# A change to a kernel

A Trainium2 kernel in raw Bass. Each change is traced through the code before it is run; then its result is given, and at the end why.

## The inputs

From the reference program:

~~~python
kernel_name = 'mk_lm_tower_d1_tok_ids1024_r4_519e41'
~~~

The reference program's inputs, by name, type and shape:

~~~text
x: int32 [8, 1024]
L0_tok_emb_table: float32 [64, 179]
L0_tok_proj_w: float32 [77, 2112]
L0_tok_proj_b: float32 [77]
L0_tok_window: float32 [64]
L0_attn_Wq: float32 [256, 256]
L0_attn_bq: float32 [256]
L0_attn_Wk: float32 [256, 256]
L0_attn_bk: float32 [256]
L0_attn_Wv: float32 [256, 256]
L0_attn_bv: float32 [256]
L0_attn_Wo: float32 [256, 256]
L0_attn_bo: float32 [256]
L0_ffn_w_router: float32 [8, 256]
L0_ffn_w_gate: float32 [512, 256]
L0_ffn_w_down: float32 [8, 256, 512]
~~~

## The kernel

This version passes the check below. Parts that the changes do not touch are left out, as marked.

~~~python
import concourse.bass as bass
from concourse import mybir
from contextlib import ExitStack
F32 = mybir.dt.float32
BF16 = mybir.dt.bfloat16
I32 = mybir.dt.int32
U32 = mybir.dt.uint32
ALU = mybir.AluOpType
ACT = mybir.ActivationFunctionType
AX = mybir.AxisListType
B, T, V, D = 8, 1024, 64, 256
P = 128
NT = T // P
# ... lines 14 to 17 left out
NH, HD, HALF = 16, 16, 8
GH, NG = 4, 4
# ... lines 20 to 23 left out
SCALE = HD ** -0.5
EPS = 1e-5
STACK = 6 * HD
VW = 32
# ... lines 28 to 142 left out
def build(nc, ins, out):
# ... lines 144 to 146 left out
    with top:
        def dram(name, shape, dt):
            return nc.dram_tensor(name, shape, dt, kind="Internal").ap()
        scratch = {
            "parts": dram("parts", [B, 2, 3, HD, NH, T], BF16),
# ... lines 152 to 164 left out
def wait_for(eng, sem, value):
    if not isinstance(value, int) or value > 0:
        eng.wait_ge(sem, value)
def features(nc, scratch, keep, x_frames, pw, window, c_dft, c_ident, c_mask, c_iota):
    ctx = ExitStack()
    with ctx:
        def sb(name, shape, dt=F32):
            return ctx.enter_context(nc.sbuf_tensor(name, shape, dt))
        def sem(name):
            return ctx.enter_context(nc.semaphore(name))
# ... lines 175 to 194 left out
        loaded, consts_in, masks_kept = sem("loaded"), sem("consts_in"), sem("masks_kept")
        zero_set, zero_out = sem("zero_set"), sem("zero_out")
        ids_float, window_on = sem("ids_float"), sem("window_on")
        onehot_made, spectrum_done = sem("onehot_made"), sem("spectrum_done")
        squared, powered, mag_done = sem("squared"), sem("powered"), sem("mag_done")
        z_done, z_copied, z_turned, z_kept = sem("z_done"), sem("z_copied"), sem("z_turned"), sem("z_kept")
# ... lines 201 to 252 left out
                nc.scalar.activation(mag[:], power[:], ACT.Sqrt).then_inc(mag_done, 1)
            @block.tensor
            def _(pe):
                pe.wait_ge(window_on, 1)
                for n, (a, k) in enumerate(groups):
                    pe.wait_ge(onehot_made, n + 1)
                    if n >= 2:
                        pe.wait_ge(squared, n - 1)
                    for i in range(k):
                        mm = nc.tensor.matmul(bank[n % 2][0:V, i * W:(i + 1) * W], onehot[:, n % 2, i, :],
                                              dftw[:], start=True, stop=True)
                    mm.then_inc(spectrum_done, 1)
                pe.wait_ge(mag_done, 1)
                pe.wait_ge(consts_in, 32)
                for f in range(NFREQ):
                    mm = nc.tensor.matmul(zbank[0:DST, 0:BF], pw_sb[:, f, :], mag[:, :, f],
                                          start=(f == 0), stop=(f == NFREQ - 1))
                mm.then_inc(z_done, 1)
                pe.wait_ge(z_copied, 1)
                for b in range(B):
                    if b >= 2:
                        pe.wait_ge(z_kept, b - 1)
                    nc.tensor.transpose(tbank[b % 2][0:NFRAME, 0:DST], zT[:, b * NFRAME:(b + 1) * NFRAME],
                                        keep["ident"][0:DST, 0:DST]).then_inc(z_turned, 1)
def attention(nc, scratch, keep, x_tok, emb, pb, wq, bq, wk, bk, wv, bv, wo, bo, wr, c_interp, c_rope):
    ctx = ExitStack()
    with ctx:
        def sb(name, shape, dt=F32):
            return ctx.enter_context(nc.sbuf_tensor(name, shape, dt))
        def sem(name):
            return ctx.enter_context(nc.semaphore(name))
        def psum(name, shape):
            return ctx.enter_context(nc.psum_tensor(name, shape, F32))
        ident = keep["ident"]
        identb, mask_q, mask_k = keep["b16"][:, 0, :], keep["b16"][:, 1, :], keep["b16"][:, 2, :]
        KE = V + NFRAME + 1
        e_lhs = sb("e_lhs", [KE, T])
        ids = e_lhs[0:V, :].bitcast(I32)
        e_rhs = sb("e_rhs", [KE, D])
        iota_p = keep["iota"][:, V:V + 1]
        rope = sb("rope", [P, 2, T])
        wq_sb, wk_sb, wv_sb, wo_sb = (sb(n, [P, 2, D]) for n in ("wq_sb", "wk_sb", "wv_sb", "wo_sb"))
        wr_sb = sb("wr_sb", [P, 2, NE])
        qk_bias = sb("qk_bias", [P, 2, 2])
        bv_sb, bo_sb = sb("bv_sb", [P, D]), sb("bo_sb", [P, D])
        h = sb("h", [P, NT, D])
        hp = sb("hp", [P, NT, D])
        xn = sb("xn", [P, NT, D])
        stats = sb("stats", [P, 2, NT, 6])
        mv = sb("mv", [P, 2, NT, 2])
        var, guess, newton = (sb(n, [P, 2, NT]) for n in ("var", "guess", "newton"))
        rstd = sb("rstd", [P, 2, 2, NT])
        half_bits = sb("half_bits", [P, 2, NT], I32)
        guess_bits = sb("guess_bits", [P, 2, NT], I32)
        xnT = sb("xnT", [P, 2, T])
        qk = sb("qk", [P, 2, 2, T])
        rot = sb("rot", [P, 2, 2, T // 2])
        turned = sb("turned", [P, 2, 2, T // 2])
        parts = sb("parts_sb", [P, 2, 3, 2, T // 2], BF16)
        qs = sb("qs", [P, 2, GH, T], BF16)
        ks = sb("ks", [P, 2, GH, T], BF16)
        vals = sb("vals", [P, NT, NH, VW])
        vnext = sb("vnext", [P, NT, NH, HD])
        probs = sb("probs", [P, 2, GH, T])
        mx = sb("mx", [P, NT, GH])
        mx2 = sb("mx2", [P, NT // 2, GH])
        mparts = sb("mparts", [P, 2, GH, NT], BF16)
        mrest = sb("mrest", [P, NT, GH])
        mT = sb("mT", [2 * GH * NT, P], BF16)
        sums = sb("sums", [P, 2, 512])
        rec = sb("rec", [P, 4, GH, 1])
        attn = sb("attn", [P, NT, D])
# ... lines 325 to 331 stand in the diff
                                                    ("stats_done", "aggr_done", "rstd_done", "normed"))
        h_out, hp_in, hp_biased, h2_out, xn2_out = sem("h_out"), sem("hp_in"), sem("hp_biased"), sem("h2_out"), sem("xn2_out")
        rot_dve, rot_pool = sem("rot_dve"), sem("rot_pool")
        parts_out = [sem("q_parts_out"), sem("k_parts_out")]
        stack_in = sem("stack_in")
        st_done, exp_done, pv_done, pv_half, pv_freed = (sem("st_done"), sem("exp_done"), sem("pv_done"),
                                                         sem("pv_half"), sem("pv_freed"))
        max_joined, m_hi, m_diff, m_parts, m_rows = (
            sem("max_joined"), sem("m_hi"), sem("m_diff"), sem("m_parts"), sem("m_rows"))
        rec_done, vals_in = sem("rec_done"), sem("vals_in")
        ROT = 10
        LOADS = 6
        NTILES = NG * TILES_OF_GROUP
        N_W = 10
        block = ctx.enter_context(nc.Block())
        def wait_freed(eng, rg, use):
            act_reads, n = rg.freed(use)
            wait_for(eng, ring_freed_act if act_reads else ring_freed_dve, n)
        def take(pe, rg, use):
            n = rg.at[use]
            if n >= NB:
                wait_freed(pe, rg, rg.uses[n - NB])
            elif n == 0:
                wait_for(pe, ring_freed_act, rg.start[1])
                wait_for(pe, ring_freed_dve, rg.start[2])
            return ring[n % NB]
        def filled(eng, rg, use):
            eng.wait_ge(ring_filled, rg.filled(use))
            return ring[rg.at[use] % NB]
        def rotary(eng, ops, rg, b, i, c, buf, rot_sem, start, n):
            cols = slice(c * 512, (c + 1) * 512)
            x1, x2 = qk[:, i, 0, cols], qk[:, i, 1, cols]
            cos, sin = rope[:, 0, cols], rope[:, 1, cols]
            t1, t2, both = rot[:, buf, 0, :], rot[:, buf, 1, :], rot[:, buf]
            if n == 0:
                wait_freed(eng, rg, ("qk", 4 * i + 2 * c + 1))
            if n not in (1, 4):
                wait_for(eng, rot_sem, start + n)
            if n == 6:
                wait_for(eng, parts_out[i], 16 * (2 * b + c))
            eng.nop(nofuse=True)
            if n == 0:
                ins = ops.tensor_tensor(t1, x1, cos, ALU.mult)
            elif n == 1:
                ins = ops.tensor_tensor(t2, x2, sin, ALU.mult)
            elif n == 2:
                ins = ops.tensor_tensor(turned[:, buf, 0, :], t1, t2, ALU.subtract)
            elif n == 3:
                ins = ops.tensor_tensor(t1, x1, sin, ALU.mult)
            elif n == 4:
                ins = ops.tensor_tensor(t2, x2, cos, ALU.mult)
            elif n == 5:
                ins = ops.tensor_tensor(turned[:, buf, 1, :], t1, t2, ALU.add)
            elif n == 6:
                ins = ops.tensor_copy(parts[:, i, 0], turned[:, buf])
            elif n == 7:
                ins = ops.tensor_tensor(both, turned[:, buf], parts[:, i, 0], ALU.subtract)
            elif n == 8:
                ins = ops.tensor_copy(parts[:, i, 1], both)
            else:
                ins = ops.tensor_tensor(parts[:, i, 2], both, parts[:, i, 1], ALU.subtract)
            ins.then_inc(rot_sem, 1)
        DVE_ROT, FIRST_ROT = [(0, 0), (1, 1)], [(0, 0), (0, 1), (1, 1)]
        def turn_start(b, i, c):
            if isinstance(b, int) and b == 0:
                return (rot_pool, 0) if (i, c) == (1, 0) else (rot_dve, ROT * FIRST_ROT.index((i, c)))
            if (i, c) in ((1, 0), (0, 1)):
                return rot_pool, ROT * (2 * b - 1 + (i == 0))
            return rot_dve, ROT * (2 * b + 1 + i)
        def dve_rotary(dve, rg, b, turn, n):
            i, c = (FIRST_ROT if isinstance(b, int) and b == 0 else DVE_ROT)[turn]
# ... lines 403 to 411 left out
        def _(sp):
# ... lines 413 to 425 left out
            def stacks(b, g):
# ... lines 427 to 430 left out
                wait_for(sp, st_done, b * NTILES + (g - 1) * TILES_OF_GROUP)
                sp.nop(nofuse=True)
                for row, term, n in ((0, 0, 3), (3, 1, 2), (5, 2, 1)):
                    for i, buf in enumerate((qs, ks)):
                        terms = (slice(0, n), slice(term, term + 1))[i]
                        src = scratch["parts"][bass.ds(b, 1), i, terms, :, g * GH:(g + 1) * GH, :]
                        src = src.rearrange("o s d h t -> (o s) d h t")
                        if i == 1:
                            src = src.to_broadcast([n, HD, GH, T])
                        sp.dma_start(buf[row * HD:(row + n) * HD, g % 2, :, :], src).then_inc(stack_in, 16)
            def shift_rows(rg, g):
                wait_freed(sp, rg, ("mT", g))
                sp.dma_start(qs[STACK:STACK + 2, g % 2, :, :], mT[:]).then_inc(m_rows, 16)
            def load_hp(b):
                wait_for(sp, h2_out, 16 * b)
                sp.nop(nofuse=True)
                sp.wait_ge(h_out, 16 * (b + 1))
                sp.nop(nofuse=True)
                sp.dma_start(hp[:], rows_of("h", b)).then_inc(hp_in, 16)
            def store_h2(rg, b):
                wait_freed(sp, rg, ("wo", 3))
                sp.nop(nofuse=True)
                sp.dma_start(rows_of("h2", b), hp[:]).then_inc(h2_out, 16)
            def store_xn2(b):
                sp.wait_ge(normed[1], NT * (b + 1))
                sp.nop(nofuse=True)
                sp.dma_start(rows_of("xn2", b), xn[:]).then_inc(xn2_out, 16)
            def body(b, rg, pre, post):
                stacks(b, 1)
                if pre:
                    load_ids(rg, b + 1)
                if post:
                    load_hp(b - 1)
                if pre:
                    store_h(rg, b + 1)
                shift_rows(rg, 1)
                stacks(b, 2)
                if post:
                    store_h2(rg, b - 1)
                shift_rows(rg, 2)
                stacks(b, 3)
                if post:
                    store_xn2(b - 1)
                shift_rows(rg, 3)
                if pre:
                    stacks(b + 1, 0)
                    shift_rows(rg, NG)
            rg = Ring("pro")
            load_ids(rg, 0)
            sp.dma_start(e_lhs[V:KE, :], c_interp).then_inc(emb_in, 16)
            sp.wait_ge(set_once, 1)
            sp.dma_start(e_rhs[0:V, 0:DEMB], emb).then_inc(emb_in, 16)
            sp.dma_start(e_rhs[KE - 1:KE, DEMB:D], pb).then_inc(emb_in, 16)
            for dst, src in w_rows:
                sp.dma_start(dst, src).then_inc(weights_in, 16)
            store_h(rg, 0)
            for i, c in ((0, 0), (0, 1), (1, 0), (1, 1)):
                store_parts(sp, 0, i, c)
            stacks(0, 0)
            shift_rows(rg, NG)
            body(0, Ring("first"), True, False)
            with sp.Fori(1, B - 1) as b:
                body(b, Ring("mid", b), True, True)
            body(B - 1, Ring("last", B - 1), False, True)
            load_hp(B - 1)
            store_h2(Ring("end"), B - 1)
            store_xn2(B - 1)
            sp.wait_ge(h2_out, 16 * B)
            sp.wait_ge(xn2_out, 16 * B)
            sp.wait_ge(h_out, 16 * B)
            sp.wait_ge(m_rows, 16 * NG * B)
# ... lines 502 to 507 stand in the diff
                    wait_freed(pool, rg, ("v", 3))
                wait_for(pool, pv_done, (b - 1) * STEPS + (g + 1) * NSTEP)
                pool.nop(nofuse=True)
                nc.gpsimd.tensor_copy(vals[:, :, g * GH:(g + 1) * GH, 0:HD],
                                      vnext[:, :, g * GH:(g + 1) * GH, :]).then_inc(vals_in, 1)
            def turn(rg, b, i, c):
                for n in range(ROT):
                    rotary(pool, nc.gpsimd, rg, b, i, c, 1, *turn_start(b, i, c), n)
            def add_bias(b):
                pool.wait_ge(hp_in, 16 * (b + 1))
                nc.gpsimd.tensor_tensor(hp[:], hp[:], bo_sb[:].unsqueeze(1).to_broadcast([P, NT, D]),
                                        ALU.add).then_inc(hp_biased, 1)
            def body(b, rg, pre, post):
                if post:
                    copy_values(None, b, 3)
                    add_bias(b - 1)
                if pre:
                    turn(rg, b + 1, 1, 0)
                    copy_values(rg, b + 1, 0)
# ... lines 527 to 533 stand in the diff
            body(0, Ring("first"), True, False)
            with pool.Fori(1, B - 1) as b:
                body(b, Ring("mid", b), True, True)
            body(B - 1, Ring("last", B - 1), False, True)
            add_bias(B - 1)
        @block.scalar
        def _(act):
            def evac(rg, use, b):
                name, k = use
                src = filled(act, rg, use)[:]
                if name == "emb":
                    if k == 0:
                        wait_for(act, h_out, 16 * b)
                        wait_for(act, stats_done[0], NT * b)
                        wait_for(act, normed[0], NT * b)
                    nc.scalar.activation(h[:, 2 * k:2 * k + 2, :].rearrange("p t d -> p (t d)"), src,
                                         ACT.Copy).then_inc(ring_freed_act, 1)
                elif name == "qk":
                    i, c, half = k // 4, k // 2 % 2, k % 2
                    nc.scalar.activation(qk[:, i, half, c * 512:(c + 1) * 512], src, ACT.Identity,
                                         bias=qk_bias[:, i, half:half + 1]).then_inc(ring_freed_act, 1)
                else:
                    nc.scalar.activation(xnT[:, :, 256 * k:256 * (k + 1)], src.rearrange("p (c t) -> p c t", c=2),
                                         ACT.Copy).then_inc(ring_freed_act, 1)
            def exps(b, s, k, done):
                t = s % NSTEP
                act.wait_ge(st_done, b * NTILES + done + 1)
                if k == 0:
                    wait_for(act, pv_done, b * STEPS + s - 1)
                dst = probs[:, s % 2, k, :] if t < NSTEP - 1 else probs[:, s % 2, 2 * k:2 * k + 2, 0:512]
                src = st[done % 2][:] if t < NSTEP - 1 else st[done % 2][:].rearrange("p (h q) -> p h q", h=2)
                nc.scalar.activation(dst, src, ACT.Exp, scale=SCALE).then_inc(exp_done, 1)
            def copy_sums(b, g, half):
                if g < 0:
                    b, g = b - 1, NG - 1
                if half == 0:
                    act.wait_ge(pv_half, b * NG + g + 1)
                else:
                    act.wait_ge(pv_done, b * STEPS + (g + 1) * NSTEP)
                wait_for(act, rec_done, 2 * NG * b + 2 * g + half - 1)
                nc.scalar.activation(sums[:, half, :], pv[:], ACT.Copy).then_inc(pv_freed, 1)
            def body(b, rg, pre, post):
                done = 0
                for s in range(STEPS):
                    for k in range(TILES_OF_STEP[s % NSTEP]):
                        exps(b, s, k, done)
                        done += 1
                        if k == 1:
                            for g, half in copied_in(s, post):
                                copy_sums(b, g, half)
                        if pre and (s, k) in STORES:
                            store_parts(act, b + 1, *STORES[s, k])
                        for use in extra_uses(s, k, pre, post):
                            if by_act(use):
                                evac(rg, use, b + 1 if (s, k) in PRE_USES else b - 1)
            rg = Ring("pro")
            for name in ("emb", "xT"):
                for k in range(4):
                    evac(rg, (name, k), 0)
            act.wait_ge(weights_in, 16 * N_W)
            for k in QK_ORDER:
                evac(rg, ("qk", k), 0)
            body(0, Ring("first"), True, False)
            with act.Fori(1, B - 1) as b:
                body(b, Ring("mid", b), True, True)
            body(B - 1, Ring("last", B - 1), False, True)
            copy_sums(B, -1, 1)
            rg = Ring("end")
            for name in ("aT", "x2T"):
                for k in range(4):
                    evac(rg, (name, k), B - 1)
# ... lines 605 to 614 stand in the diff
                    nc.vector.bn_stats(stats[:, f, t, :], (h, hp)[f][:, t, :]).then_inc(stats_done[f], 1)
            def deviation(b, f):
                dve.wait_ge(stats_done[f], NT * (b + 1))
                wait_for(dve, normed[f], NT * b)
                dve.nop(nofuse=True)
                for t in range(NT):
                    nc.vector.bn_aggr(mv[:, f, t, :], stats[:, f, t, :]).then_inc(aggr_done[f], 1)
                dve.wait_ge(aggr_done[f], NT * (b + 1))
                n = 12 * b
                def step(ins):
                    ins.then_inc(rstd_done[f], 1)
                step(nc.vector.tensor_scalar(var[:, f], mv[:, f, :, 1], EPS, None, ALU.add))
                dve.wait_ge(rstd_done[f], n + 1)
                step(nc.vector.tensor_scalar(half_bits[:, f], var[:, f].bitcast(I32), 1, None, ALU.arith_shift_right))
                dve.wait_ge(rstd_done[f], n + 2)
                step(nc.vector.tensor_scalar(guess_bits[:, f], half_bits[:, f], -1.0, float(0x5F3759DF),
                                             ALU.mult, ALU.add))
                dve.wait_ge(rstd_done[f], n + 3)
                y = guess_bits[:, f].bitcast(F32)
                for r in range(3):
                    step(nc.vector.tensor_tensor(newton[:, f], y, y, ALU.mult))
                    dve.wait_ge(rstd_done[f], n + 3 * r + 4)
                    step(nc.vector.scalar_tensor_tensor(guess[:, f], newton[:, f], -0.5, var[:, f], ALU.mult, ALU.mult))
                    dve.wait_ge(rstd_done[f], n + 3 * r + 5)
                    step(nc.vector.scalar_tensor_tensor(rstd[:, f, r % 2], guess[:, f], 1.5, y, ALU.add, ALU.mult))
                    dve.wait_ge(rstd_done[f], n + 3 * r + 6)
                    y = rstd[:, f, r % 2]
            def normalise(rg, b, f, tiles):
                if tiles[0] == 0:
                    wait_for(dve, xn2_out, 16 * (b - 2 if f == 0 else b))
                    wait_for(dve, ring_filled, rg.filled(("xT", 3)) if f and ("xT", 3) in rg.at else rg.start[0])
                    dve.nop(nofuse=True)
                for t in tiles:
                    nc.vector.tensor_scalar(xn[:, t, :], (h, hp)[f][:, t, :], mv[:, f, t, 0:1], rstd[:, f, 0, t:t + 1],
                                            ALU.subtract, ALU.mult).then_inc(normed[f], 1)
            def embedding_operands(b):
                dve.wait_ge(ids_in, 16 * (b + 1))
                nc.vector.tensor_scalar(e_lhs[0:V, :], ids, iota_p[0:V], None, ALU.is_equal).then_inc(e_ready, 1)
                nc.vector.tensor_copy(e_rhs[V:V + NFRAME, DEMB:D],
                                      keep["zcat"][V:V + NFRAME, bass.ds(b, 1), :].rearrange("p b d -> p (b d)")
                                      ).then_inc(e_ready, 1)
            def maxima(rg, g, m):
                i, k0, w, heads, part = MAXB[m]
                src = filled(dve, rg, ("max", g, m))[:, 0:w * len(heads)].rearrange("p (h k) -> p h k", k=w)
                dst = mx[:, i, heads[0]:heads[-1] + 1] if part == 0 else mx2[:, i - 4, heads[0]:heads[-1] + 1]
                nc.vector.tensor_reduce(dst, src, AX.X, ALU.max).then_inc(ring_freed_dve, 1)
            def shift(rg, b, g):
                at = NG * b + g + 1
                wait_freed(dve, rg, ("max", g, len(MAXB) - 1))
                nc.vector.tensor_tensor(mx[:, 4:8, :], mx[:, 4:8, :], mx2[:], ALU.max).then_inc(max_joined, 1)
                dve.wait_ge(max_joined, at)
                nc.vector.tensor_copy(mparts[:, 0].rearrange("p h i -> p i h"), mx[:]).then_inc(m_hi, 1)
                dve.wait_ge(m_hi, at)
                nc.vector.tensor_tensor(mrest[:], mx[:], mparts[:, 0].rearrange("p h i -> p i h"),
                                        ALU.subtract).then_inc(m_diff, 1)
                dve.wait_ge(m_diff, at)
                nc.vector.tensor_copy(mparts[:, 1].rearrange("p h i -> p i h"), mrest[:]).then_inc(m_parts, 1)
                bank = filled(dve, rg, ("mT", g))
                wait_for(dve, m_rows, 16 * (NG * b + g))
                nc.vector.tensor_copy(mT[:], bank[0:64, 0:64].bitcast(BF16)).then_inc(ring_freed_dve, 1)
            def scale_half(rg, b, g, half):
                src = filled(dve, rg, ("turn", g, half))[:].rearrange("p (t h v) -> p t h v", t=4, h=GH)
                if g < 0:
                    b, g = b - 1, NG - 1
                n = rg.at[("turn", g, half)] if ("turn", g, half) in rg.at else rg.at[("turn", -1, 1)]
                wait_for(dve, ring_freed_dve, rg.start[2] + counts(rg.uses[:n])[2])
                nc.vector.reciprocal(rec[:], src[:, :, :, HD:HD + 1]).then_inc(rec_done, 1)
                dve.wait_ge(rec_done, 2 * NG * b + 2 * g + half + 1)
                dst = attn[:, 4 * half:4 * half + 4, g * GH * HD:(g + 1) * GH * HD]
                nc.vector.tensor_tensor(dst.rearrange("p t (h v) -> p t h v", h=GH), src[:, :, :, 0:HD],
                                        rec[:].to_broadcast([P, 4, GH, HD]), ALU.mult).then_inc(ring_freed_dve, 1)
            def read(rg, use, b):
                name, k = use
                bank = filled(dve, rg, use)
                if name == "v":
                    if k == 0:
                        wait_for(dve, vals_in, NG * b)
                    nc.vector.tensor_tensor(vnext[:, 2 * k:2 * k + 2], bank[:].rearrange("p (t h v) -> p t h v", t=2, h=NH),
                                            bv_sb[:].rearrange("p (h v) -> p h v", h=NH).unsqueeze(1)
                                            .to_broadcast([P, 2, NH, HD]), ALU.add).then_inc(ring_freed_dve, 1)
                elif name == "wo":
                    if k == 0:
                        dve.wait_ge(hp_biased, b + 1)
                    nc.vector.tensor_tensor(hp[:, 2 * k:2 * k + 2, :], bank[:].rearrange("p (t d) -> p t d", t=2),
                                            hp[:, 2 * k:2 * k + 2, :], ALU.add).then_inc(ring_freed_dve, 1)
                else:
                    nc.vector.tensor_copy(keep["logits"][:, bass.ds(b * NT, NT), :].rearrange("p t e -> p (t e)"),
                                          bank[:, 0:NT * NE]).then_inc(ring_freed_dve, 1)
            def between(rg, b, s, k, pre, post):
                if pre:
                    if (s, k) == (0, 3):
                        embedding_operands(b + 1)
                    if s == 2:
                        norm_stats(rg, b + 1, 0, (2 * k, 2 * k + 1))
                    if (s, k) == (4, 1):
                        deviation(b + 1, 0)
                    if s == 5:
                        normalise(rg, b + 1, 0, (2 * k, 2 * k + 1))
                    n = sum(ROTARY[t] for t in ROTARY if t < (s, k))
                    for m in range(n, n + ROTARY.get((s, k), 0)):
                        dve_rotary(dve, rg, b + 1, m // ROT, m % ROT)
                if post:
                    if s == 4:
                        norm_stats(rg, b - 1, 1, range(4 * k, 4 * k + 4))
                    if (s, k) == (5, 1):
                        deviation(b - 1, 1)
                    if s == 10:
                        normalise(rg, b - 1, 1, (2 * k, 2 * k + 1))
            def body(b, rg, pre, post):
                for s in range(STEPS):
                    for k in range(TILES_OF_STEP[s % NSTEP]):
                        g, ms = max_range(s, k, pre)
                        for m in ms:
                            maxima(rg, g, m)
                        if max_turned(s, k, pre) is not None:
                            shift(rg, b, max_turned(s, k, pre))
                        for use in extra_uses(s, k, pre, post):
                            if not by_act(use):
                                read(rg, use, b + 1 if (s, k) in PRE_USES else b - 1)
                        between(rg, b, s, k, pre, post)
                    for g, half in turns_of(s, post):
                        scale_half(rg, b, g, half)
            rg = Ring("pro")
            embedding_operands(0)
            norm_stats(rg, 0, 0, range(NT))
            deviation(0, 0)
            normalise(rg, 0, 0, range(NT))
            dve.wait_ge(weights_in, 16 * N_W)
            for n in range(ROT):
                dve_rotary(dve, rg, 0, 0, n)
            for k in range(4):
                read(rg, ("v", k), 0)
            for n in range(ROT, 3 * ROT):
                dve_rotary(dve, rg, 0, n // ROT, n % ROT)
            for m in range(len(MAXB)):
                maxima(rg, NG, m)
            shift(rg, -1, NG)
            body(0, Ring("first"), True, False)
            with dve.Fori(1, B - 1) as b:
                body(b, Ring("mid", b), True, True)
            body(B - 1, Ring("last", B - 1), False, True)
            rg = Ring("end")
            scale_half(rg, B, -1, 1)
            for k in range(4):
                read(rg, ("wo", k), B - 1)
            norm_stats(rg, B - 1, 1, range(NT))
            deviation(B - 1, 1)
            normalise(rg, B - 1, 1, range(NT))
            read(rg, ("logit", 0), B - 1)
# ... lines 764 to 770 stand in the diff
                        mm = nc.tensor.transpose(bank[:, (2 * c + u) * P:(2 * c + u + 1) * P],
                                                 src[:, 2 * k + u, c * P:(c + 1) * P], ident[:])
                return mm
            def rows_product(bank, k, w_sb):
                for u in range(2):
                    t = 2 * k + u
                    for c in range(2):
                        mm = nc.tensor.matmul(bank[:, u * D:(u + 1) * D], xnT[:, c, t * P:(t + 1) * P],
                                              w_sb[:, c, :], start=(c == 0), stop=(c == 1))
                return mm
            def extra(rg, use, b):
                name, k = use
                bank = take(pe, rg, use)
                if name == "emb":
                    if k == 0:
                        pe.wait_ge(e_ready, 2 * (b + 1))
                    for u in range(2):
                        t = 2 * k + u
                        mm = nc.tensor.matmul(bank[:, u * D:(u + 1) * D], e_lhs[:, t * P:(t + 1) * P], e_rhs[:],
                                              start=True, stop=True)
                elif name in ("xT", "x2T"):
                    pe.wait_ge(normed[0 if name == "xT" else 1], NT * b + 2 * k + 2)
                    mm = turn_rows(bank, k, xn)
                elif name == "aT":
                    if k == 0:
                        wait_freed(pe, rg, ("turn", -1, 1))
                    mm = turn_rows(bank, k, attn)
                elif name == "qk":
                    i, c, half = k // 4, k // 2 % 2, k % 2
                    if k == QK_ORDER[0]:
                        wait_freed(pe, rg, ("xT", 3))
                    for ch in range(2):
                        mm = nc.tensor.matmul(bank[:], (wq_sb, wk_sb)[i][:, ch, half * P:(half + 1) * P],
                                              xnT[:, ch, c * 512:(c + 1) * 512], start=(ch == 0), stop=(ch == 1))
                elif name == "v":
                    mm = rows_product(bank, k, wv_sb)
                elif name == "wo":
                    wait_freed(pe, rg, ("aT", k))
                    mm = rows_product(bank, k, wo_sb)
                else:
                    wait_freed(pe, rg, ("x2T", 3))
                    for t in range(NT):
                        for c in range(2):
                            mm = nc.tensor.matmul(bank[:, t * NE:(t + 1) * NE], xnT[:, c, t * P:(t + 1) * P],
                                                  wr_sb[:, c, :], start=(c == 0), stop=(c == 1))
                mm.then_inc(ring_filled, 1)
            def max_bank(rg, b, g, m):
                i, k0, w, heads, part = MAXB[m]
                bank = take(pe, rg, ("max", g, m))
                if m == 0:
                    pe.wait_ge(stack_in, 16 * LOADS * (NG * b + g + 1))
                diag = P * i if P * i >= k0 and P * (i + 1) <= k0 + w else None
                for n, h_ in enumerate(heads):
                    mm = nc.tensor.matmul(bank[:, n * w:(n + 1) * w], qs[0:STACK, g % 2, h_, P * i:P * (i + 1)],
                                          ks[0:STACK, g % 2, h_, k0:k0 + w], start=True, stop=(diag is None))
                    if diag is not None:
                        o = n * w + diag - k0
                        mm = nc.tensor.matmul(bank[:, o:o + P], identb, mask_q, start=False, stop=True)
                mm.then_inc(ring_filled, 1)
            def max_turn(rg, b, g):
                bank = take(pe, rg, ("mT", g))
                pe.wait_ge(m_parts, NG * b + g + 1)
                pe.nop(nofuse=True)
                nc.tensor.transpose(bank[0:64, 0:64].bitcast(BF16), mparts[:].rearrange("p s h i -> p (s h i)"),
                                    identb).then_inc(ring_filled, 1)
            def score_tile(b, s, k, done):
                g, t = divmod(s, NSTEP)
                if t == 0 and k == 0:
                    pe.wait_ge(m_rows, 16 * (NG * b + g + 1))
                wait_for(pe, exp_done, b * NTILES + done - 1)
                tile = st[done % 2]
                for h_ in ([k] if t < NSTEP - 1 else [2 * k, 2 * k + 1]):
                    o = 0 if t < NSTEP - 1 else 512 * (h_ % 2)
                    for (half, j, col) in HEAD_TILES[t]:
                        q0, w = piece_range(half, j)
                        diag = j // 4 == half
                        mm = nc.tensor.matmul(tile[:, o + col:o + col + w], ks[0:STACK + 2, g % 2, h_, P * j:P * (j + 1)],
                                              qs[0:STACK + 2, g % 2, h_, q0:q0 + w], start=True, stop=not diag)
                        if diag:
                            mm = nc.tensor.matmul(tile[:, o + col:o + col + P], identb, mask_k, start=False, stop=True)
                mm.then_inc(st_done, 1)
            def sum_pieces(s, half):
                g, t = divmod(s, NSTEP)
                for (hf, j, col) in PV_ORDER[t][half]:
                    q0, w = piece_range(hf, j)
                    q0 -= 512 * hf
                    first, last = (j == 0), (j == (2 if hf == 0 else 7))
                    for h_ in range(GH):
                        mm = nc.tensor.matmul(pv[32 * h_:32 * h_ + VW, q0:q0 + w],
                                              vals[:, j, g * GH + h_, :], probs[:, s % 2, h_, col:col + w],
                                              start=first, stop=last)
                return mm
            def sum_step(b, s, part):
                g, t = divmod(s, NSTEP)
                if part == 0:
                    pe.wait_ge(exp_done, b * NTILES + TILES_OF_GROUP * g + sum(TILES_OF_STEP[:t + 1]))
                    if t == 0:
                        pe.wait_ge(vals_in, NG * b + g + 1)
                        wait_for(pe, pv_freed, 2 * NG * b + 2 * g)
                    if PV_ORDER[t][0]:
                        sum_pieces(s, 0).then_inc(pv_half if t == 1 else pv_done, 1)
                elif PV_ORDER[t][1]:
                    if t == 1:
                        pe.wait_ge(pv_freed, 2 * NG * b + 2 * g + 1)
                    sum_pieces(s, 1).then_inc(pv_done, 1)
            def turn_half(rg, b, g, half):
                bank = take(pe, rg, ("turn", g, half))
                if g < 0:
                    b, g = b - 1, NG - 1
                pe.wait_ge(pv_freed, 2 * NG * b + 2 * g + half + 1)
                for t in range(4):
                    mm = nc.tensor.transpose(bank[:, t * P:(t + 1) * P], sums[:, half, t * P:(t + 1) * P], ident[:])
                mm.then_inc(ring_filled, 1)
            def body(b, rg, pre, post):
                done = 0
                for s in range(STEPS):
                    tiles = TILES_OF_STEP[s % NSTEP]
                    for k in range(tiles):
                        score_tile(b, s, k, done)
                        done += 1
                        g, ms = max_range(s, k, pre)
                        for m in ms[:2]:
                            max_bank(rg, b, g, m)
                        if max_turned(s, k, pre) is not None:
                            max_turn(rg, b, max_turned(s, k, pre))
                        extras = [(use, b + 1 if (s, k) in PRE_USES else b - 1) for use in extra_uses(s, k, pre, post)]
                        if tiles == 2:
                            for use, seq in extras:
                                extra(rg, use, seq)
                        if s >= 1 or post:
                            at = (b, s - 1) if s else (b - 1, STEPS - 1)
                            if k == 1:
                                sum_step(*at, 0)
                            if k == (2 if tiles > 2 else 1):
                                sum_step(*at, 1)
                        for m in ms[2:]:
                            max_bank(rg, b, g, m)
                        if tiles > 2:
                            for use, seq in extras:
                                extra(rg, use, seq)
                    for g, half in turns_of(s, post):
                        turn_half(rg, b, g, half)
            rg = Ring("pro")
            for name in ("emb", "xT"):
                for k in range(4):
                    extra(rg, (name, k), 0)
            pe.wait_ge(weights_in, 16 * N_W)
            for k in QK_ORDER:
# ... lines 919 to 924 stand in the diff
            body(0, Ring("first"), True, False)
            with pe.Fori(1, B - 1) as b:
                body(b, Ring("mid", b), True, True)
            body(B - 1, Ring("last", B - 1), False, True)
            rg = Ring("end")
            for part in range(2):
                sum_step(B - 1, STEPS - 1, part)
            turn_half(rg, B, -1, 1)
            for name, n in (("aT", 4), ("wo", 4), ("x2T", 4), ("logit", 1)):
                for k in range(n):
                    extra(rg, (name, k), B - 1)
def experts(nc, scratch, keep, wg, wd, out):
    ctx = ExitStack()
    with ctx:
        def sb(name, shape, dt=F32):
            return ctx.enter_context(nc.sbuf_tensor(name, shape, dt))
        def sem(name):
            return ctx.enter_context(nc.semaphore(name))
        def psum(name):
            return ctx.enter_context(nc.psum_tensor(name, [P, 512], F32))
        N = NTILE
        logits = keep["logits"]
        route = {n: sb("r_" + n, [P, N, NE]) for n in
                 ("l", "g", "t", "eq", "sel", "pre", "pos", "ex", "ex2", "first", "second", "e")}
        one = {n: sb("o_" + n, [P, N]) for n in ("mx", "sum", "rs", "n0", "v2", "need", "va", "vb", "wden")}
        slot_f = sb("slot_f", [P, N, 2])
        slot = sb("slot", [P, N, 2], I32)
        weight = sb("weight", [P, N, 2])
        selb = sb("selb", [P, N, NE], BF16)
        spare = keep["iota"][:, V + 1:V + 2]
        ecap = keep["iota"][:, V + 2:V + 2 + NE]
        NC = NSLOT // P
        TG = 8
        slot_hl = sb("slot_hl", [P, 2, N, 2], I32)
        slot_hlf = sb("slot_hlf", [P, 2, N, 2], BF16)
        rows_b = sb("rows_b", [P, P], BF16)
        place_hot = sb("place_hot", [P, 2, TG, 2, P], BF16)
        tile_hot = sb("tile_hot", [P, 2, TG, 2, 3, NC], BF16)
        token_f = sb("token_f", [P, 2, NC])
        token = sb("token", [P, NC], I32)
        c_rows = keep["iota"][:, V + 2 + NE:V + 2 + NE + P]
        NX = 8
        idx = sb("idx", [P, NX, 2], I32)
        NXS = 5
        xidx = sb("xidx", [P, NXS, 2], I32)
        wg_sb = sb("wg_sb", [P, 2, HID])
        wd_sb = sb("wd_sb", [P, 2, 4, D])
        UN = 2
        NU = CAP // (UN * P)
        xs = sb("xs", [P, NXS, UN, D])
        xT = sb("xT", [P, 2, 2, UN * P])
        hT = sb("hT", [P, 2, 4, UN * P])
        ys = sb("ys", [P, 2, UN * D])
        ya = sb("ya", [P, NX, D])
        yb = sb("yb", [P, NX, D])
        hh = sb("hh", [P, NX, D])
        oo = sb("oo", [P, NX, D])
        wcol = sb("wcol", [P, NX, 2])
        tb = [psum(f"tb{i}") for i in range(2)]
        hbk = [psum(f"hbk{i}") for i in range(4)]
        yb_ = [psum(f"ybk{i}") for i in range(2)]
        w_in, tri_done, route_step = sem("w_in"), sem("tri_done"), sem("route_step")
        exp_out = sem("exp_out")
        tile_made, hot_made, hot_used = sem("tile_made"), sem("hot_made"), sem("hot_used")
        rows_made, tiles_made = sem("rows_made"), sem("tiles_made")
        idx_set = sem("idx_set")
        wd_in = [sem(f"wd_in{i}") for i in range(2)]
        xs_in = [sem(f"xs_in{i}") for i in range(NXS)]
        x_turned, xT_made, hid_done, h_made = sem("x_turned"), sem("xT_made"), sem("hid_done"), sem("h_made")
        y_done, y_copied = sem("y_done"), sem("y_copied")
        y_out = [sem(f"y_out{i}") for i in range(2)]
        gidx_set = sem("gidx_set")
        ya_in = [sem(f"ya_in{i}") for i in range(NX)]
        hh_in = [sem(f"hh_in{i}") for i in range(NX)]
        mixed, half_mixed, wcol_set = sem("mixed"), sem("half_mixed"), sem("wcol_set")
        o_out = [sem(f"o_out{i}") for i in range(NX)]
# ... lines 1001 to 1307 left out
def constants(np):
# ... lines 1309 to 1320 left out
    theta = f32(10000.0) ** (-np.arange(0, HD, 2, dtype=f32) / f32(HD))
# ... lines 1322 to 1363 left out
~~~

## The check

Each version is built for the chip and then run in the instruction-level simulator with its race detector on. The run must end, and the outputs must be finite and agree with the reference within bounds. A version can fail by a data race, a semaphore race, a deadlock, NaN or inf, wrong values, a read of memory that it has not written, or a refusal by the build. The simulator fills memory that was never written with NaN and refuses most reads of bytes that still belong to an earlier tile.

## Change 1, to the kernel above

~~~diff
--- before.py
+++ after.py
@@ -325,7 +325,7 @@
         ring = [psum(f"ring{i}", [P, 512]) for i in range(NB)]
         st = [psum(f"st{i}", [P, T]) for i in range(2)]
         pv = psum("pv", [P, 512])
-        emb_in = sem("emb_in")
+        emb_in, values_set = sem("emb_in"), sem("values_set")
         weights_in, ids_in, set_once, e_ready = sem("weights_in"), sem("ids_in"), sem("set_once"), sem("e_ready")
         ring_filled, ring_freed_act, ring_freed_dve = sem("ring_filled"), sem("ring_freed_act"), sem("ring_freed_dve")
         stats_done, aggr_done, rstd_done, normed = ([sem(f"{n}{i}") for i in range(2)] for n in
@@ -502,6 +502,11 @@
             sp.wait_ge(stack_in, 16 * LOADS * NG * B)
         @block.gpsimd
         def _(pool):
+            nc.gpsimd.memset(ks[STACK:STACK + 32, :, :, :], -1.0).then_inc(values_set, 1)
+            pool.wait_ge(values_set, 1)
+            nc.gpsimd.memset(vals[:], 0.0).then_inc(values_set, 1)
+            pool.wait_ge(values_set, 2)
+            nc.gpsimd.memset(vals[:, :, :, HD:HD + 1], 1.0).then_inc(values_set, 1)
             pool.wait_ge(weights_in, 16 * N_W)
             def copy_values(rg, b, g):
                 if rg:
@@ -527,7 +532,7 @@
                     turn(rg, b + 1, 0, 1)
                     for g in (1, 2):
                         copy_values(rg, b + 1, g)
-            pool.wait_ge(set_once, 4)
+            pool.wait_ge(values_set, 3)
             turn(Ring("pro"), 0, 1, 0)
             for g in range(NG):
                 copy_values(Ring("pro"), 0, g)
@@ -605,10 +610,7 @@
         @block.vector
         def _(dve):
             nc.vector.memset(e_rhs[:], 0.0).then_inc(set_once, 1)
-            nc.vector.memset(ks[STACK:STACK + 32, :, :, :], -1.0).then_inc(set_once, 1)
-            nc.vector.memset(vals[:], 0.0).then_inc(set_once, 1)
-            dve.wait_ge(set_once, 3)
-            nc.vector.memset(vals[:, :, :, HD:HD + 1], 1.0).then_inc(set_once, 1)
+            dve.wait_ge(set_once, 1)
             def norm_stats(rg, b, f, tiles):
                 for t in tiles:
                     wait_freed(dve, rg, (("emb", "wo")[f], t // 2))
@@ -764,7 +766,7 @@
         @block.tensor
         def _(pe):
             pe.wait_ge(emb_in, 48)
-            pe.wait_ge(set_once, 4)
+            pe.wait_ge(set_once, 1)
             def turn_rows(bank, k, src):
                 for c in range(2):
                     for u in range(2):
@@ -919,6 +921,7 @@
                 extra(rg, ("qk", k), 0)
             for k in range(4):
                 extra(rg, ("v", k), 0)
+            pe.wait_ge(values_set, 3)
             for m in range(len(MAXB)):
                 max_bank(rg, -1, NG, m)
             max_turn(rg, -1, NG)
~~~

### Trace

1. The diff, hunk by hunk.
- Semaphores: `values_set` is created beside `emb_in`.
- Head of the `gpsimd` block: memset of `ks[96:128]` to -1.0, wait 1, memset of `vals` to 0.0, wait 2, memset of column HD = 16 of `vals` to 1.0. Each memset increments `values_set`.
- Pool, before its first `turn`: `set_once` >= 4 becomes `values_set` >= 3.
- Vector head: the three memsets and the wait on 3 go, and `dve.wait_ge(set_once, 1)` stands in their place.
- Tensor head: `set_once` >= 4 becomes >= 1.
- Tensor prologue: `values_set` >= 3 is added after the four `v` products and before the `MAXB` loop.

2. Operands on the new engine. STACK = 6 * 16 = 96, so `ks[96:128, :, :, :]` is 32 partitions starting at 96, BF16, with 2 * 4 * 1024 contiguous elements each. `vals` is fp32 [128, 8, 16, 32]. The column slice is [128, 8, 16, 1], which is a partition dimension and at most three free ones. All are SBUF, and the Trainium skill's GPSIMD engine reference lists `memset` among that engine's common operations and bars it only from PSUM. No PSUM operand appears, so the operands stand.

3. Overlap of the two `vals` memsets. The second rewrites column 16 of what the first zeroed. Counts on the only incrementing engine: 1 after `ks`, 2 after the zero fill, 3 after the ones. `pool.wait_ge(values_set, 2)` sits between the fill and the ones, so the ones go down after the whole fill has landed. The final value is zeros in 17:32, ones in 16, and 0:16 waiting for values.

4. Does `copy_values` run ahead of the zero fill? In the prologue Pool runs `wait_ge(weights_in, 160)`, then `wait_ge(values_set, 3)`, then the ten `rotary` steps, then `copy_values` for g = 0..3 into `vals[:, :, g*4:(g+1)*4, 0:16]`. All three memsets are complete before the first copy. Columns 0:16 do not meet column 16, and later trips never rewrite the ones. The order is closed by the wait on 3.

5. Readers of `vals`. Only `sum_pieces` on TensorE reads it. Its first use is in body(0) at s = 1, part 0, for (b, s-1) = (0, 0): `pe.wait_ge(vals_in, NG * 0 + 0 + 1)`. The increment to 1 belongs to a copy issued after Pool observed `values_set` = 3. Independently, TensorE has waited for `values_set` >= 3 in the prologue. A middle trip, b = 3, g = 2, waits for `vals_in` >= 15; the last group waits for 32. These are unchanged. Both routes cover all 32 columns, including 16:32, which no copy writes.

6. Readers of `ks` rows 96 and 97. `max_bank` takes `ks[0:STACK, ...]`, rows 0 to 95, so it never touches them. `score_tile` takes `ks[0:STACK + 2, ...]`, and it first runs in body(0), after the new TensorE wait. Earlier prologue work reads `e_lhs`, `e_rhs`, `xn`, `xnT`, `ident` and weights: `emb`, `xT`, `qk`, `v`. None of it reads `ks` or `vals`. Is the lowered wait at the head too early for any of these? No read there concerns the moved memsets.

7. Other writers of `ks`. `stacks` writes `buf[row*16:(row+n)*16]` with (0,3), (3,2), (5,1), hence rows 0:48, 48:80, 80:96. Top row is 95. The Pool memset starts at 96, so the DMAs and the memset are disjoint even when concurrent. `shift_rows` writes `qs` at 96:98, another tensor.

8. `set_once` with a single increment. DVE increments it once, after `e_rhs`. Printed waits: SP at 1, DVE at 1, TensorE at 1. All are satisfied by that increment, and nothing printed still asks for 3 or 4. Lines 403 to 425 are left out, so a wait there cannot be excluded, but none is shown.

9. Order on `e_rhs`. The memset covers all [KE, D]. SP waits for 1, then writes `e_rhs[0:V, 0:DEMB]` and `e_rhs[KE-1:KE, DEMB:D]`. DVE writes `e_rhs[V:V+NFRAME, DEMB:D]` in `embedding_operands(0)`. The old wait on 3 also ordered this copy after the memset; the new wait on 1 follows the memset directly, so the copy still overwrites landed bytes. The DVE copy and the DMAs name different rows. TensorE waits for `emb_in` >= 48 (three DMAs of 16), `set_once` >= 1 and `e_ready` >= 2 before the first embedding product.

10. Can a wait hang? The Pool memsets depend on nothing but themselves, being first in its block. `values_set` reaches 3, and TensorE's wait comes after products whose feeds come from DVE and ACT. DVE's prologue rotary uses `rot_dve`. Pool's `turn` waits on ring releases from `qk` products, which TensorE issues before its new wait. No cycle forms.

11. Semaphore ordering of `values_set`. It has one incrementing engine, and each increment up to 2 is waited for before the next is issued. The waits at 3 are met only by the third. TensorE's observation is of the final value, and nothing clears it within the block. One more semaphore is a small addition.

12. First use of the memory in this phase. Memory of `features` may lie under `ks` or `vals`. The initial writes in attention come from several engines at once, such as SP's load of `c_interp` into `e_lhs` and the DVE memset of `e_rhs`, so separation between phases cannot rest on DVE alone. The closing code of the blocks is not printed. The move adds an early Pool write of the same kind as SP's early writes.

13. Weighing. No fault was found. The riskiest new access is TensorE's read of `ks` rows 96:98 in `score_tile`, which lost the cover of `set_once` >= 4; `pe.wait_ge(values_set, 3)` before the `MAXB` loop closes it. For `vals`, Pool's own wait and `vals_in` close it. The forecast is a pass, with the left-out lines and the phase boundary as the remaining doubt.

Verdict before the run: it passes the check (chance of passing: 94 in 100).

### Result

The version passed the check.

## Why change 1 passed

A near version failed with a data race:

~~~text
RaceCondition: Single-core race (core 0)
WRITE(e_rhs) without proper synchronization with prior op WRITE(e_rhs) which is DVE instruction #54, but this WRITE is only synchronized with DVE instructions through #53.
Prior Instruction I-2161 : DVE Memset out=[dt.float32@e_rhs_set:[[256, 82], [1, 256]]] mode=Const constant=0  update:S[set_once]++1
Current Instruction I-2164 : DVE TensorCopy out=[dt.float32@e_rhs_set+16563:[[256, 17], [1, 77]]] in=[dt.float32@zcat_set+39424:[[616, 17], [1, 77]]]  update:S[e_ready]++1
~~~

From that version to this one:

~~~diff
--- before.py
+++ after.py
@@ -611,4 +611,5 @@
         def _(dve):
             nc.vector.memset(e_rhs[:], 0.0).then_inc(set_once, 1)
+            dve.wait_ge(set_once, 1)
             def norm_stats(rg, b, f, tiles):
                 for t in tiles:
~~~

The tightest place is `e_rhs` on the Vector engine. `nc.vector.memset(e_rhs[:], 0.0)` writes all 82 rows of 256 columns. The first `embedding_operands(0)` then copies into `e_rhs[V:V + NFRAME, DEMB:D]`, which the message prints as 17 rows of 77 columns at offset 16563 (64 * 256 + 179). The two writes overlap on one engine. Before the change, `dve.wait_ge(set_once, 3)` also ordered them, although it stood there for the `vals` memsets. The change moves those memsets away and removes that wait.

What keeps the order now is `dve.wait_ge(set_once, 1)`, directly after the memset. The copy's own wait, on `ids_in`, concerns the token ids and not the memset's completion.

The near version differs only by lacking that line. Its message names this pair: Memset I-2161 with `S[set_once]++1`, and TensorCopy I-2164, which is synchronized only through DVE instruction #53 while the memset is #54. The rule, from the message, is that program order on DVE does not order two overlapping writes. The Trainium skill's Vector engine page agrees in kind: the DRAIN between operations is "**not** a data-visibility fence". Its measured cases are reads after writes, so an error from this write pair on the chip is not run.

The trace in hindsight. Step 9 decided the case: it saw that the removed wait on 3 "also ordered this copy after the memset" and that the wait on 1 takes over that duty. Its rows recount correctly: 64 for the embedding, 17 for the copy and 1 for `pb`, 82 in all, and three DMAs give 48. Step 13 ranked another access as the riskiest, while the near run shows that the `e_rhs` pair was the one a single missing line exposed. Steps 8 and 12 left open an unseen wait on `set_once` and the boundary with the earlier phase; the pass settles both for the simulator only.

To carry over. When memsets and the wait behind them are moved off the Vector engine, check which other overlapping write that wait also ordered, such as the memset of `e_rhs` before the copy into it, and find the line that orders it now.
